# A change to a kernel

A Trainium2 kernel in raw Bass. Each change is traced through the code before it is run; then its result is given, and at the end why.

## The inputs

From the reference program:

~~~python
kernel_name = 'mk_hybrid_d1_jaxref_r4_5c9068'
~~~

The reference program's inputs, by name, type and shape:

~~~text
L0_attn_a_x: float32 [4, 1024, 256]
L0_attn_a_ln_gamma: float32 [256]
L0_attn_a_ln_beta: float32 [256]
L0_attn_a_w_qkv: float32 [256, 768]
L0_attn_a_b_qkv: float32 [768]
L0_attn_a_w_out: float32 [256, 256]
L0_attn_a_b_out: float32 [256]
L0_attn_b_Wk: float32 [64, 256]
L0_attn_b_Wv: float32 [64, 256]
L0_attn_b_Wq: float32 [64, 256]
L0_attn_b_Wo: float32 [256, 64]
L0_attn_b_ckw: float32 [64, 4]
L0_attn_b_ckb: float32 [64]
L0_attn_b_cvw: float32 [64, 4]
L0_attn_b_cvb: float32 [64]
L0_attn_b_cqw: float32 [64, 4]
L0_attn_b_cqb: float32 [64]
L0_attn_b_mW1: float32 [64, 64]
L0_attn_b_mW2: float32 [64, 64]
L0_attn_b_aW: float32 [64, 256]
L0_attn_b_ab: float32 [64]
L0_attn_b_eW: float32 [64, 256]
L0_attn_b_eb: float32 [64]
L0_attn_b_tW: float32 [64, 256]
L0_attn_b_tb: float32 [64]
L0_attn_b_norm_g: float32 [256]
L0_attn_b_gW: float32 [256, 256]
L0_attn_b_gb: float32 [256]
L0_ffn_weight: float32 [256, 256]
~~~

## The kernel

This version passes the check below. Parts that the changes do not touch are left out, as marked.

~~~python
from contextlib import ExitStack
import numpy as np
import concourse.bass as bass
from concourse import mybir
ALU = mybir.AluOpType
ACT = mybir.ActivationFunctionType
AX = mybir.AxisListType
F32 = mybir.dt.float32
BF16 = mybir.dt.bfloat16
P = 128
B, T, C = 4, 1024, 256
TOK = B * T
H, HD = 16, 16
CH = C // P
CHUNK = 512
NCH = TOK // CHUNK
TPC = CHUNK // P
NT = TOK // P
LN_EPS = 1e-5
RMS_EPS = 1e-6
class Steps:
    def __init__(self, eng, sem):
        self.eng, self.sem, self.base, self.k = eng, sem, 0, 0
    def at(self, base):
        self.base, self.k = base, 0
# ... lines 26 to 31 left out
COL_K, COL_Q, COL_V = 8, 13, 18
COL_GATE_B = 23
NCOLS = 26
# ... lines 35 to 38 left out
def moments(dve, steps, src, stats, mv, ready, passed):
    n = src.shape[1]
    for i in range(n):
        steps.did(dve.bn_stats(stats[:, i, :], src[:, i, :]))
    steps.settle()
    dve.sem_inc(passed, 1)
    for i in range(n):
        ins = dve.bn_aggr(mv[:, i, :], stats[:, i, :])
    ins.then_inc(ready, 1)
def normalise(dve, src, mv, rstd, dst, ready):
    n = src.shape[1]
# ... lines 50 to 57 stand in the diff
        col = col.unsqueeze(len(col.shape))
    return col.to_broadcast(shape)
def inverse_deviation(pool, steps, var, const, tmp, rstd, ready):
    steps.did(pool.tensor_tensor(tmp, var, scalar(const, S_LN_EPS, tmp.shape), ALU.add))
    steps.settle()
    pool.tensor_tensor(rstd, tmp, scalar(const, S_MINUS_HALF, rstd.shape), ALU.pow).then_inc(ready, 1)
def project(nc, x, w_qkv, cols, rows, const, qk_parts, v_all, xres):
    with ExitStack() as ctx:
        def sb(name, shape, dt=F32):
            return ctx.enter_context(nc.sbuf_tensor(name, shape, dt))
        sems = []
        ctx.callback(retire, nc, sems)
        def sem(name):
            sems.append(nc.alloc_semaphore("p1_" + name))
            return sems[-1]
# ... lines 73 to 76 left out
        hT = sb("hT", [P, 2, CH, CHUNK])
        res = sb("res", [P, 2, TPC, C])
        stats = sb("stats", [P, 2, TPC, 6])
        mv, rstd = sb("mv", [P, 2, TPC, 2]), sb("rstd", [P, 2, TPC])
# ... lines 81 to 83 left out
        ps_t = ctx.enter_context(nc.psum_tensor("ps_t", [P, CH, CHUNK], F32))
        ps_qk = ctx.enter_context(nc.psum_tensor("ps_qk", [P, 4, CHUNK], F32))
        ps_v = ctx.enter_context(nc.psum_tensor("ps_v", [P, 2, 2, C], F32))
        w_in, x_in = sem("weights_loaded"), [sem("x_loaded_even"), sem("x_loaded_odd")]
        y_ready, h_ready, hT_ready = sem("y_ready"), sem("h_ready"), sem("hT_ready")
        y_added, hT_turned, v_ready = sem("y_added"), sem("hT_in_psum"), sem("v_in_psum")
# ... lines 90 to 93 left out
        v_taken, own, pool_own = sem("v_taken"), sem("vector_steps"), sem("pool_steps")
        res_ready, res_out, passed = sem("res_ready"), sem("res_stored"), sem("passed")
        xres_c = xres.rearrange("(n i p) c -> n p i c", i=TPC, p=P)
        x_c = x.rearrange("(n i p) c -> n p i c", i=TPC, p=P)
        ROUNDS = NCH // 2
# ... lines 99 to 101 left out
            def load(r, s):
                sp.wait_ge(y_added, 2 * r + s)
                sp.dma_start(xin[:, s], x_c[2 * r + s]).then_inc(x_in[s], 16)
# ... lines 105 to 136 left out
            def norm_h(r, s):
                n = 2 * r + s
                dve.wait_ge(rstd_y, n + 1)
                dve.wait_ge(hT_turned, n)
                normalise(dve, y[:, s], mv[:, 1], rstd[:, 1], h[:, s], h_ready)
# ... lines 142 to 158 left out
            def step(r, s, after):
                steps.at(2 * TPC * (2 * r + s + 2))
                if after:
                    norm_x(r + 1, s)
                rests(r, s)
                if after:
                    norm_y(r + 1, s)
                values(r, s)
                if after:
                    norm_h(r + 1, s)
# ... lines 169 to 182 left out
            def deviation(r, s, k, var_ready, ready):
                n = 2 * r + s
                pool.wait_ge(var_ready, n + 1)
                steps.at(2 * n + k)
                inverse_deviation(pool, steps, mv[:, k, :, 1], const, tmp[:], rstd[:, k], ready)
# ... lines 188 to 200 left out
            def step(r, s, after):
                if after:
                    deviation(r + 1, s, 0, var_x, rstd_x)
                lows(r, s)
                if after:
                    deviation(r + 1, s, 1, var_y, rstd_y)
                    residual(r + 1, s)
# ... lines 208 to 282 left out
GH = 4
NG = B * H // GH
CG = GH * HD
QC = T // CHUNK
# ... lines 287 to 291 left out
MROW = PAIRS * HD
ROWS = MROW + 2
SLOTS = 3
# ... lines 295 to 301 stand in the diff
        def sem(name):
            return ctx.enter_context(nc.semaphore("p2_" + name))
        q_st = [sb(f"q_stack{i}", [ROWS, GH, T], BF16) for i in range(SLOTS)]
        k_st = [sb(f"k_stack{i}", [ROWS, GH, T], BF16) for i in range(SLOTS)]
        v_st = [sb(f"v_ones{i}", [P, KT, GH, 2 * HD]) for i in range(SLOTS)]
        prob = [sb(f"prob{i}", [P, GH, CHUNK]) for i in range(P_RING)]
        maxes = sb("maxes", [P, M_MMS // 2, 2])
# ... lines 309 to 315 stand in the diff
        stack_in = [sem(f"stack{i}_loaded") for i in range(SLOTS)]
        ones_set, v_set = sem("ones_set"), sem("v_placed")
        m_ready, m_taken, m_turned = sem("scores_for_max"), sem("max_taken"), sem("max_turned")
        m_in = [sem(f"max_rows_placed{i}") for i in range(QC)]
        m_stored = [sem(f"max_stored{i}") for i in range(QC)]
        neg_rows = nc.dram_tensor("neg_rows", (QC, 32, P), BF16).ap()
# ... lines 322 to 328 stand in the diff
        def _(sp):
            def load(g, slot):
                for qk, stack, part in ((0, q_st, Q_PART), (1, k_st, K_PART)):
                    src = qk_parts[qk, bass.ds(g * CG, CG)].rearrange("(h d) a t -> d a h t", d=HD)
                    for i in range(PAIRS):
                        sp.dma_start(stack[slot][i * HD:(i + 1) * HD], src[:, part[i]]).then_inc(stack_in[slot], 16)
            def place_max(g, slot, qc):
# ... lines 336 to 339 left out
                sp.dma_start(q_st[slot][MROW:ROWS, :, qc * CHUNK:(qc + 1) * CHUNK],
                             neg_rows[qc].rearrange("(a h t) q -> a h (t q)", a=2, h=GH)).then_inc(m_in[qc], 16)
# ... lines 342 to 347 stand in the diff
                        sp.wait_ge(exp_done, EXPS * g + 2)
                    load(g + 2, (u + 2) % SLOTS)
                if not first:
# ... lines 351 to 362 left out
            for g in range(3):
                group(g, g, first=g == 0)
            with sp.Fori(1, 4) as it:
                for u in range(3):
# ... lines 367 to 373 stand in the diff
            def place_v(g, slot, first=False):
                if not first:
# ... lines 376 to 394 stand in the diff
                    for kt in range(KT):
                        n = UNITS * g + KT * qc + kt
                        act.wait_ge(pv_done, n)
                        for pair in range(2):
                            act.wait_ge(s_ready, 2 * n + pair + 1)
                            act.activation(prob[(UNITS * u + KT * qc + kt) % P_RING][:, 2 * pair:2 * pair + 2], ps_s[:, pair],
                                           ACT.Exp, scale=HD ** -0.5).then_inc(exp_done, 1)
# ... lines 402 to 509 left out
HALF = 64
LO, HI = slice(0, HALF), slice(HALF, P)
MC = 128
# ... lines 513 to 519 stand in the diff
        def sem(name):
# ... lines 521 to 529 stand in the diff
        sig_e, sig_a, sig_t, relu_t, soft = (sb(n, [P, CHUNK]) for n in ("sig_e", "sig_a", "sig_t", "relu_t", "soft"))
        eta, keep = sb("eta", [P, CHUNK]), sb("keep", [P, CHUNK])
        E, fz, kT = sb("E", [P, TPC, MC]), sb("fz", [P, TPC, MC]), sb("kT", [P, TPC, HALF])
        squares = sb("squares", [P, TPC, HALF])
        ab, C_, G, aqb = ([sb(f"{k}{s}", [P, CHUNK]) for s in range(2)] for k in ("ab", "C", "G", "aqb"))
        kce, vT = [sb(f"kce{s}", [P, TPC, P]) for s in range(2)], [sb(f"vT{s}", [P, TPC, HALF]) for s in range(2)]
        small = [sb(f"small{s}", [P, TPC, 6]) for s in range(2)]
        ps_a = ctx.enter_context(nc.psum_tensor("p3_a", [P, 2, 2, C], F32))
# ... lines 538 to 629 stand in the diff
                n = 2 * r + s
# ... lines 631 to 642 stand in the diff
                n = 2 * r + s
                tiles = bass.ds(TPC * n, TPC)
                pool.wait_ge(scanned, n + 1)
                pool.wait_ge(q_dup[s], 16 * r + 16)
                pool.tensor_tensor(aqb[s][:], ab[s][:], q_c[s][:], ALU.mult)
                pool.wait_ge(kv_taken, n + 1)
                for j in range(2):
# ... lines 650 to 669 stand in the diff
            for k in range(3):
                act.activation(pre[k][0][:, 0:HALO], cols[LO, 0:HALO], ACT.Copy, scale=0.0).then_inc(halo_set, 1)
            def copy_zT(r, s):
                act.wait_ge(zT_turned, 2 * r + s + 1)
                act.activation(zT[:], ps_t[:], ACT.Copy).then_inc(zT_ready, 1)
# ... lines 675 to 688 stand in the diff
                    if j == 1:
                        act.activation(relu_t[HI], ps_p[HI, 1], ACT.Relu, bias=bias(1))
                        act.activation(dst[HI], ps_p[HI, 1], ACT.Abs, bias=bias(1)).then_inc(acts, 1)
                    else:
                        act.activation(dst[HI], ps_p[HI, j], ACT.Sigmoid, bias=bias(j)).then_inc(acts, 1)
                act.wait_ge(acts, 3 * n + 3)
                act.activation(sig_t[HI], sig_t[HI], ACT.Sigmoid).then_inc(act_own, 1)
                if s:
                    for k in range(3):
                        ins = act.activation(pre[k][1][:, 0:HALO], pre[k][0][:, CHUNK:], ACT.Copy)
# ... lines 699 to 707 stand in the diff
                act.wait_ge(mean_ready, 2 * n + 2)
# ... lines 709 to 718 stand in the diff
                act.wait_ge(own_k, TPC * n)
                kv = ps_p[:, 3].rearrange("p (k i d) -> p k i d", k=2, d=HALF)
                act.activation(vT[s][:], kv[:, 1], ACT.Copy)
# ... lines 722 to 737 stand in the diff
        @block.vector
# ... lines 739 to 798 stand in the diff
                    ins = dve.tensor_tensor_scan(E[:, i], eta[:, c], const["minus_ident"][:], 0.0, ALU.mult, ALU.add)
                scan_steps.did(ins)
                scan_steps.settle()
# ... lines 802 to 808 left out
                tiles = bass.ds(TPC * n, TPC)
# ... lines 810 to 814 left out
                dve.tensor_copy(small[s][:, :, 3:4], fz[:, :, MC - 1:]).then_inc(scanned, 1)
                dve.wait_ge(kq_ready, n + 1)
                dve.tensor_tensor(G[s][:], ps_p[:, 2], C_[s][:], ALU.mult).then_inc(g_ready, 1)
                dve.wait_ge(kv_taken, n + 1)
                dve.wait_ge(own_k, TPC * n)
                for i in range(TPC):
                    ins = dve.tensor_tensor_reduce(squares[:, i], kT[:, i], kT[:, i], 1.0, 0.0, ALU.mult, ALU.add,
                                                   small[s][:, i, SMALL_K2:SMALL_K2 + 1])
# ... lines 823 to 857 stand in the diff
                    for c in range(CH):
                        ins = pe.matmul(ps_a[:, i // 2, i % 2], src[:, c, i * P:(i + 1) * P], weights[:, c], start=c == 0, stop=c == CH - 1)
# ... lines 860 to 866 left out
            def turn_z(r, s):
                n = 2 * r + s
                pe.wait_ge(z_ready, n + 1)
                pe.wait_ge(hT_ready, n)
                turn(z, zT_turned)
# ... lines 872 to 878 stand in the diff
                pe.wait_ge(h_ready, n + 1)
                pe.wait_ge(zT_ready, n + 1)
                turn(hid, hT_turned)
            def projections(r, s):
                n = 2 * r + s
                pe.wait_ge(hT_ready, n + 1)
                pe.wait_ge(gate_ready, 2 * n)
# ... lines 886 to 892 stand in the diff
                pe.wait_ge(acts, 3 * n + 3)
                for j, sig in enumerate((sig_e, sig_a)):
                    pe.matmul(ps_p[:, j], const["mean"][HI], sig[HI], start=True, stop=True).then_inc(mean_ready, 1)
            def memory_products(r, s):
# ... lines 897 to 907 left out
                ins.then_inc(kq_ready, 1)
                for k, src in enumerate((k_c[s], v_c[s])):
                    for i in range(TPC):
# ... lines 911 to 936 stand in the diff
            return ctx.enter_context(nc.sbuf_tensor("p0_" + name, shape, dt))
        sems = []
        ctx.callback(retire, nc, sems)
        def sem(name):
            sems.append(nc.alloc_semaphore("p0_" + name))
            return sems[-1]
        wt, size, small, ones = sb("wt", [P, CH, C]), sb("size", [P, CH, C]), sb("small", [P, 8]), sb("ones", [P, P])
        ps = ctx.enter_context(nc.psum_tensor("p0_ps", [P, 1], F32))
        vec_in, w_in, made, row_sums, total, own = map(sem, ("vectors", "weight", "pool_steps", "row_sums", "total", "vector_steps"))
        block = ctx.enter_context(nc.Block())
        @block.sync
        def _(sp):
            sp.dma_start(wt[:], w["w_ffn"].rearrange("(g p) n -> p g n", p=P)).then_inc(w_in, 16)
            sp.dma_start(cols[:], w["cols"]).then_inc(vec_in, 16)
# ... lines 951 to 996 left out
def remember(nc, const, rows, w, mem, x2, hidT, out):
    with ExitStack() as ctx:
        def sb(name, shape, dt=F32):
            return ctx.enter_context(nc.sbuf_tensor("p4_" + name, shape, dt))
        def sem(name):
            return ctx.enter_context(nc.semaphore("p4_" + name))
        def two(name, shape):
            return [sb(f"{name}{s}", shape) for s in range(2)]
        kv, vT, kce, small = two("kv", [P, B, MC]), two("vT", [P, B, HALF]), two("kce", [P, B, P]), two("small", [P, B, 6])
        aqb, G, C_, ab = two("aqb", [P, B, MC]), two("G", [P, B, MC]), two("C", [P, B, MC]), two("ab", [P, B, MC])
        xr, hT = two("x", [P, B, C]), two("hT", [P, CH, B, P])
# ... lines 1008 to 1010 left out
        sgF, sgT, aT, ds, u = sb("sgF", [P, B, MC]), sb("sgT", [P, B, HALF]), sb("aT", [P, B, HALF]), sb("ds", [P, B, HALF]), sb("u", [P, B, HALF])
# ... lines 1012 to 1017 left out
        gate, gated, z, zT = sb("gate", [P, B, C]), sb("gated", [P, B, C]), sb("z", [P, B, C]), sb("zT", [P, CH, B * P])
# ... lines 1019 to 1021 left out
        stats, mv, rstd, tmp = sb("stats", [P, B, 6]), sb("mv", [P, B, 2]), sb("rstd", [P, B]), sb("tmp", [P, B])
# ... lines 1023 to 1029 left out
        z_ready, sg_ready, aF_ready, aT_ready = map(sem, ("z1_in_psum", "sigmoids_and_w2", "aF", "aT"))
        p_ready, e_ready, da_ready, pool_ready = map(sem, ("predictions_in_psum", "eF_and_eT", "da_in_psum", "mixer_slope_ace"))
        squares_a, squares_e, norm_ready, pow_ready, g_ready, st_ready, ws_ready = map(sem, (
            "a_norms", "e_norms", "gradient_norms", "inverse_norms", "gradients", "states_in_psum", "states"))
        z2_ready, sg2_ready, h_ready, ah_ready, G2_ready, hab_ready, r_ready, rF_ready = map(sem, (
            "z2_in_psum", "sigmoid_2", "h", "ah_in_psum", "G2", "h_scaled", "r_in_psum", "rF"))
        gate_ready, o_ready, ms_ready, rms_ready, gate_taken, gated_ready, x3_ready = map(sem, (
            "gate_in_psum", "out_in_psum", "mean_squares", "inverse_rms", "gate", "gate_normed", "x3"))
        y_ready, var_ready, rstd_ready, zn_ready, zT_turned, zT_ready, f_ready, x4_ready, x4_out = map(sem, (
            "y", "variance", "rstd", "z", "zT_in_psum", "zT", "ffn_in_psum", "x4", "x4_stored"))
        da_taken, passed = sem("da_taken"), sem("passed")
        NORM_STEPS, WEIGHTS = B + 4, 16 * 4
        own_n, own_s, own_p, own_a = map(sem, ("norm_steps", "stats_steps", "pool_steps", "pool_slope_steps"))
        passed_dve = sem("passed_dve")
        tok = lambda a: a.rearrange("(b c p) n -> c p b n", b=B, p=P)
# ... lines 1045 to 1167 left out
            def step(c, s, chain=True, outputs=True):
                t = 1 - s
                if chain: c1(c, s)
                if outputs: o1(c - 1, t)
                if chain: c2(c, s)
                if outputs: o2(c - 1, t)
                if chain: c3(c, s)
                if outputs:
                    gates(c - 1, t)
                    o3(c - 1, t)
                    o4(c - 1, t)
                if chain: c4(c, s)
                if outputs:
                    turn(c - 1, t)
                    ffn(c - 1, t)
# ... lines 1183 to 1219 left out
            def copy_zT(c):
                act.wait_ge(zT_turned, c + 1)
                act.activation(zT[:], ps_g[:], ACT.Copy).then_inc(zT_ready, 1)
            def step(c, s, chain=True, outputs=True):
                if chain: c1(c, s)
                if outputs: sigmoid2(c - 1)
                if chain:
                    squares(aT, 0, aT_ready, c + 1, squares_a)
                    squares(eT, 1, e_ready, 2 * c + 2, squares_e)
                if outputs:
                    r_out(c - 1)
                    mean_squares(c - 1)
                if chain: c4(c, s)
                if outputs: copy_zT(c - 1)
# ... lines 1234 to 1280 left out
            def deviation(c):
                pool.wait_ge(var_ready, c + 1)
                steps = Steps(pool, own_p)
                steps.at(2 * c + 1)
                inverse_deviation(pool, steps, mv[:, :, 1], const, tmp[:], rstd[:], rstd_ready)
            def step(c, s, chain=True, outputs=True):
                t = 1 - s
                if chain: c1(c, s)
                if outputs: scale_h(c - 1, t)
                if outputs: norm_gate(c - 1)
                if chain: c4(c)
                if outputs:
                    inverse_rms(c - 1)
                    deviation(c - 1)
# ... lines 1295 to 1301 left out
        def _(dve):
# ... lines 1303 to 1370 left out
            def add_ffn(c, s):
                for k in range(2):
                    dve.wait_ge(f_ready, 2 * c + k + 1)
                    x_k = xr[s][:, 2 * k:2 * k + 2]
                    dve.tensor_tensor(x_k, x_k, ps_o[:, k], ALU.add).then_inc(x4_ready, 1)
            def step(c, s, chain=True, outputs=True):
                t = 1 - s
                if chain: c1(c, s)
                if outputs: o1(c - 1, t)
                if chain: c2(c, s)
                if outputs:
                    o2(c - 1, t)
                    take_gate(c - 1)
                if chain: c3(c, s)
                if outputs:
                    combine(c - 1, t)
                    finish(c - 1, t)
                    add_ffn(c - 1, t)
# ... lines 1389 to 1395 left out
def build(nc, t, out):
    with ExitStack() as ctx:
        def sb(name, shape, dt=F32):
            return ctx.enter_context(nc.sbuf_tensor(name, shape, dt))
        def dram(name, shape, dt=F32):
            return nc.dram_tensor(name, shape, dt).ap()
        cols, rows = sb("cols", [P, NCOLS]), sb("rows", [P, 4, C])
        const = {"ident": sb("ident", [P, P]), "minus_ident": sb("minus_ident", [P, P]), "ident2": sb("ident2", [P, HALF]),
                 "zeros": sb("zeros", [P, MC]), "mean": sb("mean", [P, P]), "scalars": sb("scalars", [P, len(SCALARS)]),
# ... lines 1405 to 1420 stand in the diff
    attn = lambda n: inp["L0_attn_a_" + n]
    memo = lambda n: inp["L0_attn_b_" + n]
# ... lines 1423 to 1425 left out
    cols = np.zeros((P, NCOLS), np.float32)
    for v, at in ((attn("ln_gamma"), COL_GAMMA), (attn("ln_beta"), COL_BETA), (attn("b_qkv")[:2 * C], COL_BQK)):
        cols[:, at:at + v.size // P] = v.reshape(-1, P).T
    for at, n in ((COL_K, "ck"), (COL_Q, "cq"), (COL_V, "cv")):
# ... lines 1430 to 1451 left out
~~~

## The check

Each version is built for the chip and then run in the instruction-level simulator with its race detector on. The run must end, and the outputs must be finite and agree with the reference within bounds. A version can fail by a data race, a semaphore race, a deadlock, NaN or inf, wrong values, a read of memory that it has not written, or a refusal by the build. The simulator fills memory that was never written with NaN and refuses most reads of bytes that still belong to an earlier tile.

## Change 1, to the kernel above

~~~diff
--- before.py
+++ after.py
@@ -50,8 +50,8 @@
     for i in range(n):
         ins = dve.tensor_scalar(dst[:, i, :], src[:, i, :], mv[:, i, 0:1], rstd[:, i:i + 1], ALU.subtract, ALU.mult)
     ins.then_inc(ready, 1)
-SCALARS = (-0.5, LN_EPS, RMS_EPS, 1.0)
-S_MINUS_HALF, S_LN_EPS, S_RMS_EPS, S_ONE = range(4)
+SCALARS = (-0.5, LN_EPS, RMS_EPS, 1.0, -1.0)
+S_MINUS_HALF, S_LN_EPS, S_RMS_EPS, S_ONE, S_MINUS_ONE = range(5)
 def scalar(const, which, shape):
     col = const["scalars"][:, which:which + 1]
     for _ in shape[2:]:
@@ -295,7 +295,7 @@
 P_RING = 3
 M_RING = 3
 M_MMS = GH * (CHUNK // P) * (T // CHUNK)
-def attend(nc, qk_parts, v_all, oT):
+def attend(nc, const, qk_parts, v_all, oT, invT):
     with ExitStack() as ctx:
         def sb(name, shape, dt=F32):
             return ctx.enter_context(nc.sbuf_tensor(name, shape, dt))
@@ -309,7 +309,7 @@
         maxm = sb("maxm", [P, M_MMS // 2])
         neg = sb("neg_max", [P, 2, M_MMS // 2], BF16)
         negT = [sb(f"neg_maxT{i}", [P, 32], BF16) for i in range(QC)]
-        o_sb = [sb(f"o_sb{i}", [P, CHUNK]) for i in range(QC)]
+        o_sb, inv_sb = ([sb(f"{k}{i}", [P, CHUNK]) for i in range(QC)] for k in ("o_sb", "inv_sb"))
         ps_s = ctx.enter_context(nc.psum_tensor("ps_s", [P, 2, 2, CHUNK], F32))
         ps_m = ctx.enter_context(nc.psum_tensor("ps_m", [P, M_RING, CHUNK], F32))
         ps_o = ctx.enter_context(nc.psum_tensor("ps_o", [P, CHUNK], F32))
@@ -322,7 +322,8 @@
         s_ready = sem("scores_for_exp")
         exp_done, pv_done = sem("exp_done"), sem("pv_done")
         o_taken, o_out = sem("o_taken"), [sem(f"o_stored{i}") for i in range(QC)]
-        own, pool_own = sem("vector_steps"), sem("pool_steps")
+        own, inverted = sem("vector_steps"), sem("inverses")
+        inv_out = [sem(f"inverses_stored{i}") for i in range(QC)]
         EXPS, UNITS = 2 * QC * KT, QC * KT
         block = ctx.enter_context(nc.Block())
         @block.sync
@@ -342,6 +343,8 @@
             def store(g, qc):
                 sp.wait_ge(o_taken, QC * g + qc + 1)
                 sp.dma_start(oT[bass.ds(g * P, P), qc * CHUNK:(qc + 1) * CHUNK], o_sb[qc][:]).then_inc(o_out[qc], 16)
+                sp.wait_ge(inverted, QC * g + qc + 1)
+                sp.dma_start(invT[bass.ds(g * P, P), qc * CHUNK:(qc + 1) * CHUNK], inv_sb[qc][:]).then_inc(inv_out[qc], 16)
             def group(g, u, load_ahead=True, first=False, last=False):
                 if load_ahead:
                     if not first:
@@ -367,7 +370,7 @@
                     group(3 * it + u, u)
             for g in range(12, NG):
                 group(g, g % 3, load_ahead=g + 2 < NG, last=g == NG - 1)
-            for s in o_out:
+            for s in (*o_out, *inv_out):
                 sp.wait_ge(s, 16 * NG)
         @block.gpsimd
         def _(pool):
@@ -376,19 +379,32 @@
                     pool.wait_ge(pv_done, UNITS * (g - 2) + 2)
                 pool.tensor_copy(v_st[slot][:, :, :, 0:HD],
                                  v_all[:, bass.ds(g, 1)].rearrange("p g k (h d) -> p (g k) h d", d=HD)).then_inc(v_set, 1)
+            def invert(g, qc):
+                pool.wait_ge(o_taken, QC * g + qc + 1)
+                pool.wait_ge(inv_out[qc], 16 * g)
+                pool.tensor_tensor(inv_sb[qc][:], o_sb[qc][:], scalar(const, S_MINUS_ONE, [P, CHUNK]), ALU.pow).then_inc(inverted, 1)
             for i in range(SLOTS):
                 pool.memset(v_st[i][:, :, :, HD:], 1.0).then_inc(ones_set, 1)
                 place_v(i, i, first=True)
+            invert(0, 0)
             with pool.Fori(1, 5) as it:
                 for u in range(3):
-                    place_v(3 * it + u, u)
+                    g = 3 * it + u
+                    place_v(g, u)
+                    invert(g - 3, 1)
+                    invert(g - 2, 0)
             place_v(NG - 1, 0)
+            for g in range(NG - 3, NG):
+                if g > NG - 3:
+                    invert(g, 0)
+                invert(g, 1)
         @block.scalar
         def _(act):
             act.sem_inc(exp_done, 2)
             def take_o(g, qc):
                 act.wait_ge(pv_done, UNITS * g + KT * (qc + 1) + 2)
                 act.wait_ge(o_out[qc], 16 * g)
+                act.wait_ge(inverted, QC * g)
                 act.activation(o_sb[qc][:], ps_o[:], ACT.Copy).then_inc(o_taken, 1)
             def group(g, u, first=False):
                 for qc in range(QC):
@@ -513,7 +529,7 @@
 NM = T // MC
 SMALL_C, SMALL_E, SMALL_AB, SMALL_F, SMALL_THETA, SMALL_K2 = range(6)
 HALO = 3
-def mix(nc, const, cols, w, oT, xres, x2, hidT_out, mem):
+def mix(nc, const, cols, w, oT, invT, xres, x2, hidT_out, mem):
     with ExitStack() as ctx:
         def sb(name, shape, dt=F32):
             return ctx.enter_context(nc.sbuf_tensor("p3_" + name, shape, dt))
@@ -521,9 +537,10 @@
             return ctx.enter_context(nc.semaphore("p3_" + name))
         w_out, w_t, w_p = sb("w_out", [P, CH, C]), const["ternary"], sb("w_p", [P, CH, 3 * P])
         o = [sb(f"o{s}", [P, CH, CHUNK]) for s in range(2)]
-        osum = sb("osum", [P, CH, CHUNK])
-        xr = [sb(f"x{s}", [P, TPC, C]) for s in range(2)]
-        z, hid, zT, hT = sb("z", [P, TPC, C]), sb("hid", [P, TPC, C]), sb("zT", [P, CH, CHUNK]), sb("hT", [P, CH, CHUNK])
+        inv = [sb(f"inverse_sums{s}", [P, CH, CHUNK]) for s in range(2)]
+        x_in_t, x1_t, x2_t = ([sb(f"{k}{s}", [P, TPC, C]) for s in range(2)] for k in ("x_in", "x1", "x2"))
+        z, hid, zT = sb("z", [P, TPC, C]), sb("hid", [P, TPC, C]), sb("zT", [P, CH, CHUNK])
+        hT = [sb(f"hT{s}", [P, CH, CHUNK]) for s in range(2)]
         stats, mv, rstd, tmp = sb("stats", [P, 2, TPC, 6]), sb("mv", [P, 2, TPC, 2]), sb("rstd", [P, 2, TPC]), sb("tmp", [P, TPC])
         pre = [[sb(f"pre_{k}{s}", [HALF, HALO + CHUNK]) for s in range(2)] for k in "kqv"]
         k_c, v_c, q_c = ([sb(f"{k}_c{s}", [P if k == "q" else HALF, CHUNK]) for s in range(2)] for k in "kvq")
@@ -538,92 +555,82 @@
         ps_t = ctx.enter_context(nc.psum_tensor("p3_t", [P, CH, CHUNK], F32))
         ps_p = ctx.enter_context(nc.psum_tensor("p3_p", [P, 4, CHUNK], F32))
         w_in, o_in, x_in = sem("weights"), [sem("o0"), sem("o1")], [sem("x0"), sem("x1")]
-        sum_in = sem("inverse_sums_loaded")
         o_div, w_ready, var_z, rstd_z, z_ready, zT_turned, zT_ready, f_ready = map(sem, (
             "o_divided", "w_out_in_psum", "var_z", "rstd_z", "z", "zT_in_psum", "zT", "ffn_in_psum"))
-        x2_out, var_h, rstd_h, h_ready, hT_turned, hT_ready, hT_out = map(sem, (
-            "x2_stored", "var_h", "rstd_h", "hid", "hidT_in_psum", "hidT", "hidT_stored"))
+        var_h, rstd_h, h_ready, hT_turned, hT_ready = map(sem, ("var_h", "rstd_h", "hid", "hidT_in_psum", "hidT"))
+        x2_out, hT_out = [sem("x2_stored0"), sem("x2_stored1")], [sem("hidT_stored0"), sem("hidT_stored1")]
         p_ready, acts, act_own, conv, soft_ready, mean_ready, gate_ready, th_ready, th_taken, kv_ready, kv_taken = map(sem, (
             "projections_in_psum", "projection_banks_read", "activations_steps", "convolved", "softplus", "gate_means_in_psum",
             "gates", "theta_in_psum", "theta_taken", "kvT_in_psum", "kvT_taken"))
-        kq_ready, g_ready, scanned, moved, pool_own, fz_set, halo_set, pre_ready = map(sem, (
-            "kq_in_psum", "G", "scans", "kv_moved", "pool_steps", "zeros_set", "halos_set", "oldest_taps"))
-        added, own_z, own_h, own_c, own_s, own_k = map(sem, (
-            "added_to_x", "stats_z_steps", "stats_h_steps", "convolution_steps", "scan_steps", "k_norms"))
-        sums, inverse = sb("sums", [P, CHUNK]), nc.dram_tensor("inverse_sums", (B * H, T), F32).ap()
-        sums_moved, inverted = map(sem, ("sums_moved", "inverse_sums"))
+        kq_ready, g_ready, scanned, pool_own, fz_set, halo_set, pre_ready = map(sem, (
+            "kq_in_psum", "G", "scans", "pool_steps", "zeros_set", "halos_set", "oldest_taps"))
+        added_w, added_f, own_z, own_h, own_c, own_s, own_k = map(sem, (
+            "added_to_x1", "added_to_x2", "stats_z_steps", "stats_h_steps", "convolution_steps", "scan_steps", "k_norms"))
         q_dup = [sem("q_doubled0"), sem("q_doubled1")]
         mem_done = sem("pool_memory_terms")
         ln_ready = sem("ln_ready")
-        passed_sp, passed, terms_out, TERMS = sem("passed_sp"), sem("passed"), [sem("terms_stored0"), sem("terms_stored1")], 16 * 7
+        passed, terms_out, TERMS = sem("passed"), [sem("terms_stored0"), sem("terms_stored1")], 16 * 9
         ROUNDS = NCH // 2
-        o_rows = oT.rearrange("(g h two d) t -> g h two d t", h=GH, two=2, d=HD)
         tok = lambda a: a.rearrange("(n i p) c -> n p i c", i=TPC, p=P)
         block = ctx.enter_context(nc.Block())
         @block.sync
         def _(sp):
-            def load(r, s):
-                n = 2 * r + s
-                sp.wait_ge(h_ready, n)
-                sp.sem_inc(passed_sp, 1)
-                sp.wait_ge(x2_out, 16 * n)
-                for g in range(NG // B):
-                    src = oT[bass.ds((NG // B * r + g) * P, P), s * CHUNK:(s + 1) * CHUNK].rearrange(
-                        "(h two d) t -> two h d t", two=2, d=HD)[0]
-                    sp.dma_start(o[s][HALF * (g % 2):HALF * (g % 2) + HALF, g // 2], src).then_inc(o_in[s], 16)
-                sp.wait_ge(o_div, n + 1)
+            def load(r, s, first=False):
+                n = 2 * r + s
+                if not first:
+                    sp.wait_ge(added_w, 2 * n - 2)
                 for c in range(CH):
-                    src = inverse[bass.ds(H * r + H // CH * c, H // CH), s * CHUNK:(s + 1) * CHUNK]
-                    sp.dma_start(osum[:, c], src.unsqueeze(1).to_broadcast([H // CH, HD, CHUNK])).then_inc(sum_in, 16)
-                sp.dma_start(xr[s][:], tok(xres)[2 * r + s]).then_inc(x_in[s], 16)
-            def stores(r, s):
-                n = 2 * r + s
-                sp.wait_ge(hT_ready, n + 1)
-                sp.dma_start(hidT_out[r, :, :, s * CHUNK:(s + 1) * CHUNK], hT[:]).then_inc(hT_out, 16)
+                    def heads_of(rows):
+                        return rows[bass.ds((NG // B * r + 2 * c) * P, 2 * P), s * CHUNK:(s + 1) * CHUNK].rearrange(
+                            "(h two d) t -> two h d t", two=2, d=HD)
+                    sp.dma_start(o[s][:, c], heads_of(oT)[0]).then_inc(o_in[s], 16)
+                    sp.dma_start(inv[s][:, c], heads_of(invT)[1]).then_inc(o_in[s], 16)
+                sp.dma_start(x_in_t[s][:], tok(xres)[2 * r + s]).then_inc(x_in[s], 16)
+            def store_x2(r, s):
+                sp.wait_ge(added_f, 2 * (2 * r + s) + 2)
+                sp.dma_start(tok(x2)[2 * r + s], x2_t[s][:]).then_inc(x2_out[s], 16)
+            def store_hT(r, s):
+                sp.wait_ge(hT_ready, 2 * r + s + 1)
+                sp.dma_start(hidT_out[r, :, :, s * CHUNK:(s + 1) * CHUNK], hT[s][:]).then_inc(hT_out[s], 16)
+            def store_terms(r, s):
+                n = 2 * r + s
+                at, tiles = bass.ds(CHUNK * n, CHUNK), bass.ds(TPC * n, TPC)
                 sp.wait_ge(conv, 3 * n + 3)
-                at = bass.ds(CHUNK * n, CHUNK)
-                sp.dma_start(mem["kv"][LO, at], k_c[s][:]).then_inc(moved, 16)
-                sp.dma_start(mem["kv"][HI, at], v_c[s][:]).then_inc(moved, 16)
                 sp.dma_start(q_c[s][HI], q_c[s][LO]).then_inc(q_dup[s], 16)
-                tiles = bass.ds(TPC * n, TPC)
+                sp.dma_start(mem["kv"][LO, at], k_c[s][:]).then_inc(terms_out[s], 16)
+                sp.dma_start(mem["kv"][HI, at], v_c[s][:]).then_inc(terms_out[s], 16)
                 sp.wait_ge(g_ready, n + 1)
                 for name, tile in (("ab", ab), ("C", C_), ("G", G)):
                     sp.dma_start(mem[name][:, at], tile[s][:]).then_inc(terms_out[s], 16)
                 sp.wait_ge(own_k, TPC * n + TPC)
                 sp.dma_start(mem["small"][:, tiles], small[s][:]).then_inc(terms_out[s], 16)
                 sp.wait_ge(mem_done, n + 1)
-                sp.dma_start(mem["vT"][:, tiles], vT[s][:]).then_inc(terms_out[s], 16)
+                for name, tile in (("vT", vT), ("kce", kce)):
+                    sp.dma_start(mem[name][:, tiles], tile[s][:]).then_inc(terms_out[s], 16)
                 sp.dma_start(mem["aqb"][:, at], aqb[s][:]).then_inc(terms_out[s], 16)
-                sp.dma_start(mem["kce"][:, tiles], kce[s][:]).then_inc(terms_out[s], 16)
-            def store_x2(r, s):
-                sp.wait_ge(added, 4 * (2 * r + s) + 4)
-                sp.dma_start(tok(x2)[2 * r + s], xr[s][:]).then_inc(x2_out, 16)
+            load(0, 0, first=True)
             sp.dma_start(w_out[:], w["w_out"].rearrange("(g p) n -> p g n", p=P)).then_inc(w_in, 16)
+            load(0, 1, first=True)
             sp.dma_start(w_p[:], w["w_p"].rearrange("(g p) n -> p g n", p=P)).then_inc(w_in, 16)
-            sp.dma_start(sums[:], oT.rearrange("(h r) (j t) -> r h j t", r=2 * HD, j=2)[HD]).then_inc(sums_moved, 16)
-            sp.wait_ge(inverted, 1)
-            sp.dma_start(inverse.rearrange("h (j t) -> h j t", j=2), sums[:]).then_inc(sums_moved, 16)
-            sp.wait_ge(sums_moved, 32)
-            load(0, 0)
             store_x2(0, 0)
-            load(0, 1)
+            store_hT(0, 0)
             with sp.Fori(0, ROUNDS - 1) as r:
                 for s in range(2):
+                    load(r + 1, s)
                     store_x2(r + s, 1 - s)
-                    load(r + 1, s)
-                    stores(r, s)
+                    store_hT(r + s, 1 - s)
+                    store_terms(r, s)
             store_x2(ROUNDS - 1, 1)
-            stores(ROUNDS - 1, 0)
-            stores(ROUNDS - 1, 1)
-            sp.wait_ge(x2_out, 16 * NCH)
-            sp.wait_ge(hT_out, 16 * NCH)
-            sp.wait_ge(moved, 32 * NCH)
-            for stored in terms_out:
-                sp.wait_ge(stored, TERMS * ROUNDS)
+            store_hT(ROUNDS - 1, 1)
+            store_terms(ROUNDS - 1, 0)
+            store_terms(ROUNDS - 1, 1)
+            for s in range(2):
+                sp.wait_ge(x2_out[s], 16 * ROUNDS)
+                sp.wait_ge(hT_out[s], 16 * ROUNDS)
+                sp.wait_ge(terms_out[s], TERMS * ROUNDS)
         @block.gpsimd
         def _(pool):
             steps = Steps(pool, pool_own)
-            pool.sem_inc(o_div, 1)
             pool.memset(fz[LO], 0.0).then_inc(fz_set, 1)
             pool.wait_ge(fz_set, 1)
             def deviation(r, s, k, var_ready, ready):
@@ -631,12 +638,16 @@
                 pool.wait_ge(var_ready, n + 1)
                 steps.at(2 * n + k)
                 inverse_deviation(pool, steps, mv[:, k, :, 1], const, tmp[:], rstd[:, k], ready)
-            def softplus(r, s, ahead=True):
+            def divide(r, s):
+                pool.wait_ge(o_in[s], 16 * 2 * CH * (r + 1))
+                pool.tensor_tensor(o[s][:], o[s][:], inv[s][:], ALU.mult).then_inc(o_div, 1)
+            def softplus(r, s, z_ahead, h_ahead):
                 n = 2 * r + s
                 pool.wait_ge(ln_ready, n + 1)
                 pool.wait_ge(th_ready, n)
                 pool.wait_ge(mem_done, n)
-                pool.wait_ge(rstd_z, n + (2 if ahead else 1))
+                pool.wait_ge(rstd_z, n + 1 + z_ahead)
+                pool.wait_ge(rstd_h, n + 1 + h_ahead)
                 pool.tensor_tensor(soft[HI], relu_t[HI], sig_t[HI], ALU.subtract).then_inc(soft_ready, 1)
                 pool.wait_ge(soft_ready, n + 1)
             def memory_terms(r, s):
@@ -650,20 +661,25 @@
                     last = small[s][:, :, j:j + 1].to_broadcast([P, TPC, HALF])
                     ins = pool.tensor_tensor(kce[s][:, :, j * HALF:(j + 1) * HALF], kT[:], last, ALU.mult)
                 ins.then_inc(mem_done, 1)
+            def step(r, s, z_ahead=2, h_ahead=1):
+                if z_ahead > 1:
+                    divide(r + 1, s)
+                if h_ahead:
+                    deviation(r + s, 1 - s, 1, var_h, rstd_h)
+                if z_ahead > 1:
+                    deviation(r + 1, s, 0, var_z, rstd_z)
+                softplus(r, s, z_ahead, h_ahead)
+                memory_terms(r, s)
+            divide(0, 0)
+            divide(0, 1)
             deviation(0, 0, 0, var_z, rstd_z)
             deviation(0, 0, 1, var_h, rstd_h)
+            deviation(0, 1, 0, var_z, rstd_z)
             with pool.Fori(0, ROUNDS - 1) as r:
                 for s in range(2):
-                    deviation(r + s, 1 - s, 0, var_z, rstd_z)
-                    softplus(r, s)
-                    deviation(r + s, 1 - s, 1, var_h, rstd_h)
-                    memory_terms(r, s)
-            deviation(ROUNDS - 1, 1, 0, var_z, rstd_z)
-            softplus(ROUNDS - 1, 0)
-            deviation(ROUNDS - 1, 1, 1, var_h, rstd_h)
-            memory_terms(ROUNDS - 1, 0)
-            softplus(ROUNDS - 1, 1, ahead=False)
-            memory_terms(ROUNDS - 1, 1)
+                    step(r, s)
+            step(ROUNDS - 1, 0, z_ahead=1)
+            step(ROUNDS - 1, 1, z_ahead=0, h_ahead=0)
             pool.wait_ge(mem_done, NCH)
         @block.scalar
         def _(act):
@@ -675,14 +691,15 @@
             def copy_hT(r, s):
                 n = 2 * r + s
                 act.wait_ge(hT_turned, n + 1)
-                act.wait_ge(hT_out, 16 * n)
-                act.activation(hT[:], ps_t[:], ACT.Copy).then_inc(hT_ready, 1)
+                act.wait_ge(hT_out[s], 16 * r)
+                act.activation(hT[s][:], ps_t[:], ACT.Copy).then_inc(hT_ready, 1)
             def gates(r, s):
                 n = 2 * r + s
                 base = 12 * n
                 def bias(j):
                     return cols[HI, COL_GATE_B + j:COL_GATE_B + j + 1]
                 act.wait_ge(soft_ready, n)
+                act.wait_ge(terms_out[s], TERMS * r)
                 for j, (k, dst) in enumerate(((0, sig_e), (1, sig_t), (2, sig_a))):
                     act.wait_ge(p_ready, 3 * n + j + 1)
                     act.activation(pre[k][s][:, HALO:], ps_p[LO, j], ACT.Copy).then_inc(act_own, 1)
@@ -699,9 +716,9 @@
                     ins.then_inc(act_own, 1)
                 act.wait_ge(act_own, (9 * r + 4) + (5 if s else 0))
                 for k, dst, col in ((0, k_c, COL_K), (1, q_c, COL_Q), (2, v_c, COL_V)):
-                    act.wait_ge(moved, 32 * n)
                     act.activation(dst[s][LO], pre[k][s][:, 0:CHUNK], ACT.Identity, bias=cols[LO, col + 4:col + 5],
                                    scale=cols[LO, col:col + 1]).then_inc(pre_ready, 1)
+                act.activation(sig_t[HI], sig_t[HI], ACT.Ln).then_inc(ln_ready, 1)
                 act.wait_ge(scanned, n)
                 act.wait_ge(mean_ready, 2 * n + 1)
                 act.activation(eta[:], ps_p[:, 0], ACT.Copy, scale=0.9, bias=0.05).then_inc(gate_ready, 1)
@@ -709,10 +726,7 @@
                 act.activation(keep[:], ps_p[:, 1], ACT.Copy, scale=-0.1, bias=1.0).then_inc(gate_ready, 1)
             def tails(r, s):
                 n = 2 * r + s
-                tiles = bass.ds(TPC * n, TPC)
-                act.activation(sig_t[HI], sig_t[HI], ACT.Ln).then_inc(ln_ready, 1)
                 act.wait_ge(th_ready, n + 1)
-                act.wait_ge(terms_out[s], TERMS * r)
                 act.activation(small[s][:, :, SMALL_THETA], ps_p[:, 3, 0:TPC], ACT.Copy, scale=0.02).then_inc(th_taken, 1)
                 act.wait_ge(kv_ready, n + 1)
                 act.wait_ge(mem_done, n)
@@ -722,16 +736,16 @@
                 act.activation(kT[:], kv[:, 0], ACT.Copy).then_inc(kv_taken, 1)
             copy_zT(0, 0)
             copy_hT(0, 0)
+            copy_zT(0, 1)
             with act.Fori(0, ROUNDS - 1) as r:
                 for s in range(2):
                     gates(r, s)
-                    copy_zT(r + s, 1 - s)
+                    copy_hT(r + s, 1 - s)
                     tails(r, s)
-                    copy_hT(r + s, 1 - s)
+                    copy_zT(r + 1, s)
             gates(ROUNDS - 1, 0)
-            copy_zT(ROUNDS - 1, 1)
+            copy_hT(ROUNDS - 1, 1)
             tails(ROUNDS - 1, 0)
-            copy_hT(ROUNDS - 1, 1)
             gates(ROUNDS - 1, 1)
             tails(ROUNDS - 1, 1)
             act.wait_ge(kv_taken, NCH)
@@ -739,60 +753,56 @@
         def _(dve):
             norm_steps = [Steps(dve, own_z), Steps(dve, own_h)]
             conv_steps, scan_steps = Steps(dve, own_c), Steps(dve, own_s)
-            def divide(r, s):
-                n = 2 * r + s
-                dve.wait_ge(o_in[s], 16 * 4 * (r + 1))
-                dve.wait_ge(sum_in, 16 * CH * (n + 1))
-                dve.tensor_tensor(o[s][:], o[s][:], osum[:], ALU.mult).then_inc(o_div, 1)
-            def add(r, s, k0, src_ready):
-                n = 2 * r + s
+            def norm_z(r, s):
+                n = 2 * r + s
+                dve.wait_ge(x_in[s], 16 * (r + 1))
                 for k in range(2):
-                    dve.wait_ge(src_ready, 2 * n + k + 1)
-                    x_k = xr[s][:, 2 * k:2 * k + 2]
-                    dve.tensor_tensor(x_k, x_k, ps_a[:, k], ALU.add).then_inc(added, 1)
-                dve.wait_ge(added, 4 * n + k0 + 2)
-            def norm_z(r, s):
-                n = 2 * r + s
-                dve.wait_ge(x_in[s], 16 * (r + 1))
-                add(r, s, 0, w_ready)
+                    dve.wait_ge(w_ready, 2 * n + k + 1)
+                    dve.tensor_tensor(x1_t[s][:, 2 * k:2 * k + 2], x_in_t[s][:, 2 * k:2 * k + 2], ps_a[:, k], ALU.add).then_inc(added_w, 1)
+                dve.wait_ge(added_w, 2 * n + 2)
                 norm_steps[0].at(TPC * n)
-                moments(dve, norm_steps[0], xr[s], stats[:, 0], mv[:, 0], var_z, passed)
+                moments(dve, norm_steps[0], x1_t[s], stats[:, 0], mv[:, 0], var_z, passed)
             def put_z(r, s):
                 n = 2 * r + s
                 dve.wait_ge(rstd_z, n + 1)
                 dve.wait_ge(zT_turned, n)
-                normalise(dve, xr[s], mv[:, 0], rstd[:, 0], z, z_ready)
+                normalise(dve, x1_t[s], mv[:, 0], rstd[:, 0], z, z_ready)
             def norm_h(r, s):
                 n = 2 * r + s
-                add(r, s, 2, f_ready)
+                dve.wait_ge(x2_out[s], 16 * r)
+                for k in range(2):
+                    dve.wait_ge(f_ready, 2 * n + k + 1)
+                    dve.tensor_tensor(x2_t[s][:, 2 * k:2 * k + 2], x1_t[s][:, 2 * k:2 * k + 2], ps_a[:, k], ALU.add).then_inc(added_f, 1)
+                dve.wait_ge(added_f, 2 * n + 2)
                 norm_steps[1].at(TPC * n)
-                moments(dve, norm_steps[1], xr[s], stats[:, 1], mv[:, 1], var_h, passed)
+                moments(dve, norm_steps[1], x2_t[s], stats[:, 1], mv[:, 1], var_h, passed)
             def put_h(r, s):
                 n = 2 * r + s
                 dve.wait_ge(rstd_h, n + 1)
                 dve.wait_ge(hT_turned, n)
-                normalise(dve, xr[s], mv[:, 1], rstd[:, 1], hid, h_ready)
-            def convolve(r, s):
-                n = 2 * r + s
-                conv_steps.at(6 * n)
-                work = ((0, k_c, COL_K), (1, q_c, COL_Q), (2, v_c, COL_V))
-                dve.wait_ge(pre_ready, 3 * n + 3)
-                for j in (1, 2, 3):
-                    for k, dst, col in work:
+                normalise(dve, x2_t[s], mv[:, 1], rstd[:, 1], hid, h_ready)
+            def convolve(r, s, taps):
+                n = 2 * r + s
+                conv_steps.at(6 * n + (3 if taps[0] > 1 else 0))
+                if taps[0] == 1:
+                    dve.wait_ge(pre_ready, 3 * n + 3)
+                else:
+                    dve.wait_ge(own_c, 6 * n + 3)
+                for j in taps:
+                    for k, dst, col in ((0, k_c, COL_K), (1, q_c, COL_Q), (2, v_c, COL_V)):
                         ins = dve.scalar_tensor_tensor(out=dst[s][LO], in0=pre[k][s][:, j:j + CHUNK], scalar=cols[LO, col + j:col + j + 1],
                                                        in1=dst[s][LO], op0=ALU.mult, op1=ALU.add)
                         if j < 3:
                             conv_steps.did(ins)
                         else:
                             ins.then_inc(conv, 1)
-                    if j < 3:
+                    if j == 2:
                         conv_steps.settle()
             def scans(r, s):
                 n = 2 * r + s
                 scan_steps.at(2 * n)
                 dve.wait_ge(gate_ready, 2 * n + 2)
                 dve.wait_ge(mem_done, n)
-                dve.wait_ge(terms_out[s], TERMS * r)
                 for i in range(TPC):
                     c = slice(i * MC, (i + 1) * MC)
                     dve.tensor_tensor_scan(fz[HI, i], eta[HI, c], const["zeros"][HI], 1.0, ALU.mult, ALU.add)
@@ -823,35 +833,37 @@
                     ins.then_inc(own_k, 1)
             dve.wait_ge(fz_set, 1)
             dve.wait_ge(halo_set, 3)
-            dve.wait_ge(sums_moved, 16)
-            dve.reciprocal(sums[:], sums[:]).then_inc(inverted, 1)
-            for first in (divide, norm_z, put_z, norm_h, put_h):
-                first(0, 0)
-            def step(r, s, ahead=True):
-                rr, ss = r + s, 1 - s
-                if ahead:
-                    divide(rr, ss)
-                    norm_z(rr, ss)
-                convolve(r, s)
-                if ahead:
-                    put_z(rr, ss)
-                    norm_h(rr, ss)
+            def step(r, s, z_ahead=True, h_ahead=True):
+                if h_ahead:
+                    norm_h(r + s, 1 - s)
+                convolve(r, s, (1,))
+                if h_ahead:
+                    put_h(r + s, 1 - s)
+                if z_ahead:
+                    norm_z(r + 1, s)
+                convolve(r, s, (2, 3))
+                if z_ahead:
+                    put_z(r + 1, s)
                 scans(r, s)
-                if ahead:
-                    put_h(rr, ss)
+            norm_z(0, 0)
+            put_z(0, 0)
+            norm_h(0, 0)
+            put_h(0, 0)
+            norm_z(0, 1)
+            put_z(0, 1)
             with dve.Fori(0, ROUNDS - 1) as r:
                 for s in range(2):
                     step(r, s)
-            step(ROUNDS - 1, 0)
-            step(ROUNDS - 1, 1, ahead=False)
+            step(ROUNDS - 1, 0, z_ahead=False)
+            step(ROUNDS - 1, 1, z_ahead=False, h_ahead=False)
             dve.wait_ge(own_k, TPC * NCH)
         @block.tensor
         def _(pe):
             ident = const["ident"]
             def out_products(r, s):
                 n = 2 * r + s
-                pe.wait_ge(o_div, n + 2)
-                pe.wait_ge(added, 4 * n)
+                pe.wait_ge(o_div, n + 1)
+                pe.wait_ge(added_f, 2 * n)
                 token_products(o[s], w_out, w_ready)
             def token_products(src, weights, done):
                 for i in range(TPC):
@@ -872,7 +884,7 @@
             def ffn_products(r, s):
                 n = 2 * r + s
                 pe.wait_ge(zT_ready, n + 1)
-                pe.wait_ge(added, 4 * n + 2)
+                pe.wait_ge(added_w, 2 * n + 2)
                 token_products(zT, w_t, f_ready)
             def turn_h(r, s):
                 n = 2 * r + s
@@ -886,7 +898,7 @@
                 pe.wait_ge(g_ready, n)
                 for j in range(3):
                     for c in range(CH):
-                        ins = pe.matmul(ps_p[:, j], w_p[:, c, j * P:(j + 1) * P], hT[:, c], start=c == 0, stop=c == CH - 1)
+                        ins = pe.matmul(ps_p[:, j], w_p[:, c, j * P:(j + 1) * P], hT[s][:, c], start=c == 0, stop=c == CH - 1)
                     ins.then_inc(p_ready, 1)
             def gate_means(r, s):
                 n = 2 * r + s
@@ -911,26 +923,30 @@
                         ins = pe.transpose(ps_p[:, 3, (k * TPC + i) * HALF:(k * TPC + i + 1) * HALF], src[:, i * P:(i + 1) * P],
                                            ident[LO, 0:HALF])
                 ins.then_inc(kv_ready, 1)
-            def step(r, s, ahead=True):
-                rr, ss = r + s, 1 - s
+            def step(r, s, z_ahead=True, h_ahead=True):
                 projections(r, s)
-                if ahead:
-                    out_products(rr, ss)
-                    turn_z(rr, ss)
+                if h_ahead:
+                    ffn_products(r + s, 1 - s)
+                if z_ahead:
+                    out_products(r + 1, s)
                 gate_means(r, s)
-                if ahead:
-                    ffn_products(rr, ss)
+                if h_ahead:
+                    turn_h(r + s, 1 - s)
                 memory_products(r, s)
-                if ahead:
-                    turn_h(rr, ss)
+                if z_ahead:
+                    turn_z(r + 1, s)
             pe.wait_ge(w_in, 32)
-            for first in (out_products, turn_z, ffn_products, turn_h):
-                first(0, 0)
+            out_products(0, 0)
+            turn_z(0, 0)
+            ffn_products(0, 0)
+            turn_h(0, 0)
+            out_products(0, 1)
+            turn_z(0, 1)
             with pe.Fori(0, ROUNDS - 1) as r:
                 for s in range(2):
                     step(r, s)
-            step(ROUNDS - 1, 0)
-            step(ROUNDS - 1, 1, ahead=False)
+            step(ROUNDS - 1, 0, z_ahead=False)
+            step(ROUNDS - 1, 1, z_ahead=False, h_ahead=False)
 def constants(nc, const, cols, rows, w):
     with ExitStack() as ctx:
         def sb(name, shape, dt=F32):
@@ -1405,16 +1421,16 @@
                  "ab_init": sb("ab_init", [P, 1]), "ternary": sb("ternary", [P, CH, C])}
         qk_parts = dram("qk_parts", (2, B * C, PARTS, T), BF16)
         xres, x2 = dram("xres", (TOK, C)), dram("x2", (TOK, C))
-        oT = dram("oT", (NG * P, T))
+        oT, invT = dram("oT", (NG * P, T)), dram("invT", (NG * P, T))
         hidT = dram("hidT", (B, P, CH, T))
         constants(nc, const, cols, rows, t)
         with ExitStack() as attention:
             v_all = attention.enter_context(nc.sbuf_tensor("v_all", [P, NG, KT, CG], F32))
             project(nc, t["x"], t["w_qkv"], cols, rows, const, qk_parts, v_all, xres)
-            attend(nc, qk_parts, v_all, oT)
+            attend(nc, const, qk_parts, v_all, oT, invT)
         mem = {"kv": dram("m_kv", (P, TOK)), "aqb": dram("m_aqb", (P, TOK)), "C": dram("m_C", (P, TOK)), "G": dram("m_G", (P, TOK)),
                "ab": dram("m_ab", (P, TOK)), "kce": dram("m_kce", (P, NT, P)), "vT": dram("m_vT", (P, NT, HALF)), "small": dram("m_small", (P, NT, 6))}
-        mix(nc, const, cols, t, oT, xres, x2, hidT, mem)
+        mix(nc, const, cols, t, oT, invT, xres, x2, hidT, mem)
         remember(nc, const, rows, t, mem, x2, hidT, out.rearrange("b t c -> (b t) c"))
 _OUTS = [((B, T, C), "float32")]
 def lay_out(inp):
~~~

### Trace

1. The diff, hunk by hunk.
- Scalars: `SCALARS` grows to five, new index `S_MINUS_ONE` = 4; `const["scalars"]` becomes [P, 5].
- `attend`: takes `const` and `invT`; adds `inv_sb[0..1]` (2 KiB per partition each); semaphores `inverted`, `inv_out[0..1]`; drops `pool_own`.
- `store`: a second DMA from `inv_sb[qc]` to `invT`. Final SP waits cover `inv_out`.
- GpSimd in `attend`: `invert(g, qc)` interleaved with `place_v`.
- ScalarE `take_o`: new wait on `inverted`.
- `mix`: takes `invT`; `osum`, `sums` and the DRAM `inverse` go; `inv`, `x_in`, `x1`, `x2`, and `hT` per parity are added. `divide` moves to GpSimd; `added` splits into `added_w` and `added_f`; the `moved` counts fold into `terms_out` with `TERMS` = 144; the step orders on SP, Pool, ACT, DVE and PE change.
- `build`: DRAM `invT`, new arguments.

2. Constants of `attend`. `NG = B * H // GH` = 4*16/4 = 16. `QC` = 1024/512 = 2. KT is in left-out lines; UNITS = QC*KT, and nothing below depends on its value. SP runs `range(3)`, then `Fori(1, 4)` with three groups per trip, then `range(12, NG)`, so `Fori` excludes its end. Pool's `Fori(1, 5)` therefore has it = 1..4, g = 3..14, and `place_v(NG - 1, 0)` places group 15. That is one placement for each of the 16 groups.

3. New operand of `invert`. `scalar(const, S_MINUS_ONE, [P, CHUNK])` gives a [P,1] column broadcast to [P,512]. All operands are SBUF, so the rule that GpSimd cannot touch PSUM is met, and `ALU.pow` is already run on this engine by `inverse_deviation`. The tile has five columns through `len(SCALARS)`; the lines that fill it are left out. Could the numerator rows give inf? An exact zero would; `mix` reads only `heads_of(invT)[1]`, the sum rows, but `store` copies the whole of `inv_sb[qc]`, numerator rows included, to `invT`. How the simulator treats pow of a negative base is not stated, so this remains a small open risk.

4. Buffer safety of the first groups. `invert(0, 0)` waits `o_taken` >= 1, then writes `inv_sb[0]`, `inverted` = 1. SP's store(0,0) waits `inverted` >= 1. `invert(1, 0)` waits `inv_out[0]` >= 16, the full increment of the only earlier DMA on it, so the data has left. ScalarE overwrites `o_sb[0]` for g = 1 after `inverted` >= 2, later than the read by `invert(0, 0)`, and after `o_out[0]` >= 16. For qc = 1, `inverted` >= 2 includes `invert(0, 1)`. No race here, provided the inverts come in the order (0,0),(0,1),(1,0),...

5. Does the first loop trip keep that order? Before it: (0,0). At g = 3: `place_v(3, 0)` waits `pv_done` >= UNITS + 2, group 0 finished; then `invert(0, 1)` makes `inverted` 2, and `invert(1, 0)` makes it 3. `take_o(1, 0)` needs `inverted` >= 2, supplied by `invert(0, 1)`, which needs only group 0 and its `o_taken` = 2. No cycle. At g = 4: (1,1),(2,0), giving 4 and 5. The blocked Pool does not starve a placement: `place_v(5)` waits for group 2 to be finished, later than `invert(2, 0)`.

6. A middle trip, g = 8: enters with `inverted` = 11; runs (5,1) to 12 and (6,0) to 13. `take_o(6, 0)` waits for 12. This agrees.

7. The last trip. g = 12: (9,1),(10,0), giving 20 and 21. g = 13: (10,1),(11,0), giving 22 and 23. g = 14: (11,1),(12,0), giving 24 and 25. The loop ends with `inverted` = 25, and the next pair in order is (12,1).

8. The tail: `for g in range(NG - 3, NG)` is g = 13, 14, 15. For g = 13, `if g > NG - 3` is false, so `invert(g, 0)` is skipped and `invert(13, 1)` runs. Who issues (12,1) and (13,0)? The loop's `invert(g - 3, 1)` stops at g-3 = 11 and `invert(g - 2, 0)` at g-2 = 12. The whole Pool block is printed, and no other call exists. Total inverts: 1 + 24 + 1 + 2 + 2 = 30 against 32 required.

9. Following the stall. Pool passes `place_v(15)` (`pv_done` >= 13*UNITS + 2, group 12 finished). Then `invert(13, 1)` executes `pool.wait_ge(o_taken, QC * g + qc + 1)` = 28. ScalarE: `take_o(12, 0)` and `take_o(12, 1)` need `inverted` >= 24, held, so `o_taken` reaches 26. `take_o(13, 0)` then waits `act.wait_ge(inverted, QC * g)` = 26, while `inverted` is 25. Its only increment is the one in `invert`; the name is new in `attend`, so left-out unchanged lines do not increment it. Thus ScalarE waits for Pool at 26, and Pool waits for ScalarE at `o_taken` 28. SP also stops: `store(12, 1)` waits `inverted` >= 26. No engine can release these three on any schedule.

10. Could an earlier increment make up the gap, such as a starting `sem_inc`? ScalarE's `act.sem_inc(exp_done, 2)` touches `exp_done` only. `o_taken` gains one per `take_o`, consistent with SP's unchanged `QC * g + qc + 1`. The gap stands.

11. Remaining places in `mix`, briefly. `divide(r, s)` waits `o_in[s]` >= 64(r+1): two c values times two DMAs of 16 make 64 per load, all required, so partial completions cannot satisfy it. `load(r+1, s)` waits `added_w` >= 2n-2 with n = 2(r+1)+s, so through chunk n-2, whose `out_products` read `o[s]` and whose add read `x_in_t[s]`; Pool's read of `inv[s]` preceded those products through `o_div`. `ps_a`: `out_products(n)` waits `added_f` >= 2n and `ffn_products` waits `added_w` >= 2n+2, so each write follows DVE's last read.

12. `terms_out[s]`: two kv stores, three of ab/C/G, one small, two of vT/kce, one aqb: nine, matching 16*9. The `gates` wait of `TERMS * r` precedes the k_c, q_c and v_c rewrites. `store_terms` issues these after conv, and the q duplicate comes first on its own semaphore. The dropped wait in `scans` is inherited through `gates`: `gate_ready` comes after it. This closes.

13. Space: `attend` grows 4 KiB, and the listed large tiles are far under the roughly 208 KiB usable per partition that the Trainium skill's SBUF page gives. Nothing suggests a refusal there.

14. Weighing. The certain fault is the tail of Pool's invert sequence: (12,1) and (13,0) are never issued, `inverted` freezes at 25, and Pool, ScalarE and SP wait for ever in group 13 of `attend`. It is met before any of `mix` runs. The pow of numerators is only a possible concern. The forecast is a deadlock.

Verdict before the run: it deadlocks (chance of passing: 3 in 100).

### Result

The version deadlocked.

~~~text
DeadlockException: Deadlock detected!
simulate(): machine quiescent with 7 timeline(s) still parked — deadlock:
  Core 0: ACT waits for PL, PL waits for ACT.
  The program has branches, so an instruction said to be still to come may never run.
  Core 0: ACT is stuck at I-2316 (Activation, kernel.py:408): p2_inverses (Sem119) is 25 and must be >= 26. PL I-1675 (TensorTensor, kernel.py:385) would add 1, but comes 1 instruction after I-1674, where PL is stuck; 4 more instructions would add to it.
  Core 0: PL is stuck at I-1674 (EventSemaphore, just before kernel.py:385): p2_o_taken (Sem115) is 26 and must be >= 28. ACT I-1982 (Activation, kernel.py:408) adds 1 on each pass of its loop, and ACT is stuck in that loop at I-2316; 8 more instructions would add to it.
  Core 0: SP is stuck at I-1520 (DMACopy, kernel.py:347): p2_inverses (Sem119) is 25 and must be >= 26. PL I-1675 (TensorTensor, kernel.py:385) would add 1, but comes 1 instruction after I-1674, where PL is stuck; 4 more instructions would add to it.
  Core 0: PE is stuck at I-6304 (EventSemaphore, just before kernel.py:490): p2_o_taken (Sem115) is 26 and must be >= 27. ACT I-1982 (Activation, kernel.py:408) adds 1 on each pass of its loop, and ACT is stuck in that loop at I-2316; 8 more instructions would add to it.
  Core 0: DVE is stuck at I-3974 (TensorReduce, kernel.py:437): p2_scores_for_max (Sem105) is 936 and must be >= 937. PE I-5329 (Matmult, kernel.py:473) adds 1 on each pass of its loop, and PE is stuck in that loop at I-6304; 191 more instructions would add to it.
~~~

## Trying a fix

Steps 8 and 9 found this: `p2_inverses` is 25 where ACT and SP need 26, while PL holds `p2_o_taken` 26 against 28. The repair must supply (12,1) and (13,0), in that order, before (13,1); only the tail's lower bound needs to move.

~~~diff
--- before.py
+++ after.py
@@ -395,6 +395,6 @@
                     invert(g - 2, 0)
             place_v(NG - 1, 0)
-            for g in range(NG - 3, NG):
-                if g > NG - 3:
+            for g in range(NG - 4, NG):
+                if g > NG - 4:
                     invert(g, 0)
                 invert(g, 1)
~~~

The tail now issues (12,1), (13,0) and so on to (15,1): 25 + 7 = 32 inverses, with (12,0) left to the loop. Group 12 needs only 24 inverses, so `place_v(NG - 1, 0)` still passes. No buffer is added. The main risk is `mix`, which the deadlock hid; its printed deviation bases 0 to 15, its nine term stores and its chunk orders agree, but left-out lines could still hold a fault. Chance of passing: 86 in 100.

The patched version passed the check.

The run confirms that all 32 inverses are issued in order and that `mix` then meets the check; the patched version was not run on a chip. The patch cures the fault: the two missing halves are computed and stored, with no wait loosened. It gives up neither overlap nor any part of the change. The printed code shows no other tail with this slip.

## Why change 1 failed

The rule comes from the code: `inverted` rises only in `invert`, once per call, so every wait on it needs its calls issued, and in the order that the counts assume. Before the change `take_o` waited only for `pv_done` and `o_out`, and the sums were inverted later, in `mix`. A chip would hang too (not run); the Trainium skill's page on debugging hangs lists an unsatisfiable set of semaphore waits as a cause.

The trace in hindsight. The forecast was right. Steps 7 to 9 decided it, and their counts match the message.

Step 3 rested on left-out lines for filling the scalars tile and left pow of a negative base open. The patched version passed with that operation in place, which closes the doubt for the simulator only. The passes over `mix` in steps 11 and 12 were not reached by the failing run; the patched version keeps those lines and passed. Step 13 formed no total for `mix`, and the patched version was not refused by the build.

To carry over. When work is shifted by a lag inside a loop and finished by a tail, list the last index pair that the loop issues and the first that the tail issues, and compare the total with what the final waits need.
